# A change to a kernel

A Trainium2 kernel in raw Bass. Each change is traced through the code before it is run; then its result is given, and at the end why.

## The inputs

From the reference program:

~~~python
kernel_name = 'mk_pixart_seq_d4_seqx_r8_2be6e0'
~~~

The reference program's inputs, by name, type and shape:

~~~text
x: float32 [8, 56, 128]
ctx_1024: float32 [8, 1500, 128]
cond_1024: float32 [8, 128]
L0_xcond_Wq: float32 [128, 128]
L0_xcond_bq: float32 [128]
L0_xcond_Wkv: float32 [128, 256]
L0_xcond_bkv: float32 [256]
L0_xcond_Wp: float32 [128, 128]
L0_xcond_bp: float32 [128]
L0_xcond_Wss_q: float32 [128, 256]
L0_xcond_bss_q: float32 [256]
L0_xcond_Wss_kv: float32 [128, 256]
L0_xcond_bss_kv: float32 [256]
L1_xcond_ln_gamma: float32 [128]
L1_xcond_ln_beta: float32 [128]
L1_xcond_Wq: float32 [128, 128]
L1_xcond_Wk: float32 [128, 128]
L1_xcond_Wv: float32 [128, 128]
L1_xcond_router_W: float32 [384, 3]
L1_xcond_router_b: float32 [3]
L1_xcond_e_w1: float32 [3, 384, 256]
L1_xcond_e_b1: float32 [3, 256]
L1_xcond_e_w2: float32 [3, 256, 128]
L1_xcond_e_b2: float32 [3, 128]
L1_xcond_gate_w1: float32 [384, 128]
L1_xcond_gate_b1: float32 [128]
L1_xcond_gate_w2: float32 [128, 128]
L1_xcond_gate_b2: float32 [128]
L1_xcond_out_w: float32 [128, 128]
L1_xcond_out_b: float32 [128]
L2_xcond_W_mod: float32 [128, 768]
L2_xcond_b_mod: float32 [768]
L2_xcond_W_qkv: float32 [128, 384]
L2_xcond_b_qkv: float32 [384]
L2_xcond_W_proj: float32 [128, 128]
L2_xcond_b_proj: float32 [128]
L2_xcond_W_qc: float32 [128, 128]
L2_xcond_b_qc: float32 [128]
L2_xcond_W_kvc: float32 [128, 256]
L2_xcond_b_kvc: float32 [256]
L2_xcond_W_cproj: float32 [128, 128]
L2_xcond_b_cproj: float32 [128]
L2_xcond_W_mlp1: float32 [128, 512]
L2_xcond_b_mlp1: float32 [512]
L2_xcond_W_mlp2: float32 [512, 128]
L2_xcond_b_mlp2: float32 [128]
L3_xcond_adaln_w: float32 [128, 768]
L3_xcond_adaln_b: float32 [768]
L3_xcond_qkv_w: float32 [128, 384]
L3_xcond_qkv_b: float32 [384]
L3_xcond_sa_proj_w: float32 [128, 128]
L3_xcond_sa_proj_b: float32 [128]
L3_xcond_q_w: float32 [128, 128]
L3_xcond_q_b: float32 [128]
L3_xcond_kv_w: float32 [128, 256]
L3_xcond_kv_b: float32 [256]
L3_xcond_ca_proj_w: float32 [128, 128]
L3_xcond_ca_proj_b: float32 [128]
L3_xcond_fc1_w: float32 [128, 512]
L3_xcond_fc1_b: float32 [512]
L3_xcond_fc2_w: float32 [512, 128]
L3_xcond_fc2_b: float32 [128]
~~~

## The kernel

This version passes the check below. Parts that the changes do not touch are left out, as marked.

~~~python
from contextlib import ExitStack
import concourse.bass as bass
import numpy as np
from concourse import mybir
F32 = mybir.dt.float32
BF16 = mybir.dt.bfloat16
ALU = mybir.AluOpType
ACT = mybir.ActivationFunctionType
AX = mybir.AxisListType
B, LQ, D = 8, 56, 128
S = 1500
NH, HD = 16, 8
NT = B * LQ
NC = 12
CK = S // NC
KB = 500
NJ = S // KB
CJ = KB // CK
# ... lines 19 to 21 left out
PAIRS = NH // 2
# ... lines 23 to 28 left out
OW = HD + 1
# ... lines 30 to 34 left out
RING = 3
# ... lines 36 to 93 left out
KEPT = 4
CONSTS = 7
BUFFERS = 2
# ... lines 97 to 102 left out
        self.sem, self.names, self.at = sem, names, 0
# ... lines 104 to 109 left out
class Periods:
# ... lines 111 to 113 left out
        self.at = 0
    def start(self, eng, batches):
        self.has = {d: batches.get(d) is not None for d in (-1, 0, 1, 2)}
        self.at = 0
# ... lines 118 to 124 left out
        self.at = i + 1
# ... lines 126 to 130 left out
        assert self.at in (0, len(self.names)), (self.at, self.names)
# ... lines 132 to 140 left out
    for plan, at in last.items():
# ... lines 142 to 149 left out
def later_periods(body, eng, after_first=None):
# ... lines 151 to 162 left out
def pixart_program(nc, ctx_nat, ctx_T, x_T, cond_T, weights, vectors, identity, out):
    ctx = ExitStack()
    with ctx:
# ... lines 166 to 192 left out
        own_val = sb("own_val", [LQ, B, NH, OW])
# ... lines 194 to 202 left out
        max_sb = sb("max_sb", [D, PAIRS, NJ])
# ... lines 204 to 218 left out
        ring_ps = pb("ring_ps", [D, RING, 512])
# ... lines 220 to 253 left out
        ev_t = T(6)
        logit = (q_t, k_t, o_t)
        hidden = [T(9), T(10), T(11), T(13), scratch(0), scratch(1)]
        curve = [T(8), T(14), scratch(2), scratch(3), scratch(4), scratch(5)]
        def settle(eng):
            eng.sem_inc(settled, 1)
        def slot_rows(slot):
            return slice(FIRST_ROW + slot, FIRST_ROW + slot + 15 * ROW_STEP + 1, ROW_STEP)
# ... lines 262 to 269 stand in the diff
                        sp.dma_start(qstack[slot_rows(slot), 0:PAIRS * B * QB]
                                     .rearrange("r (p k) -> r p k", p=PAIRS),
                                     qpart_sb[:, part, :, :, :].rearrange("r b e q -> r (b e q)"))\
                            .then_inc(stacked, 16)
        def stack_keys(sp, src, part, u, cols, stacked):
            for slot, (kpart, _) in enumerate(SLOTS):
                if kpart == part:
                    sp.dma_start(kstack[slot_rows(slot), u, :, cols], src[:, part, cols])\
                        .then_inc(stacked, 16)
        class Heads:
            def __init__(self, tag, wkey, wval, bkey, bval, hat, modulated=False):
                self.tag, self.wkey, self.wval, self.bkey, self.bval = tag, wkey, wval, bkey, bval
                self.hat, self.modulated = hat, modulated
                J = range(NJ)
                mm = [f"M{j}.{p}" for j in J for p in range(PAIRS)]
                self.mm = mm
                T3 = [f"T{j}" for j in J] if hat else []
                if hat:
                    beside = {0: mm[0:2], 1: ["OT", *T3, mm[2]], 2: ["OTT", "K0"], 3: mm[3:5], 4: ["K1", *mm[5:7]],
                              5: mm[7:10], 6: mm[10:12], 7: ["K2", *mm[12:14]], 8: mm[14:17], 9: mm[17:19],
                              10: mm[19:22], 11: mm[22:24]}
                else:
                    beside = {0: mm[0:1], 1: ["K0", "OT", mm[1]], 2: ["OTT", mm[2]], 3: ["K1", *mm[3:5]], 4: mm[5:7],
                              5: ["K2", *mm[7:9]], 6: mm[9:12], 7: mm[12:14], 8: mm[14:17], 9: mm[17:19],
                              10: mm[19:22], 11: mm[22:24]}
# ... lines 295 to 298 left out
                pe += ["V0", f"PV{NPV - 1}", "V1", "MTa", "MTb", "V2"]
                act = []
                for c in range(NC):
                    act += [f"E{c}", *(T3 if c == 1 else [])]
                    for j in J:
                        if f"K{j}" in beside.get(c, []):
                            act += [f"k0.{j}", f"K{j}"]
                act += ["V0", "V1", "shift1", "V2"]
                read = {"OT": ["sum0", "sum1", "norm0", "norm1"], "OTT": ["OTT"], **{m: [m] for m in mm}}
                dve = ["O", *[r for n in pe for r in read.get(n, [])], "maxall", "maxb", "part0", "part1", "shift0"]
                pool = (["deps", "dpow", "norm", "hat0", "hat1", "hat2"] if hat else []) + [f"{s}{j}" for j in J for s in ("rest", "k1.", "k2.")]
                LEAD = {"S": 0, "P": 0, "E": 0, "O": -1, "s": -1, "n": -1, "T": 2, "K": 2, "V": 2, "k": 2, "h": 2, "r": 2, "d": 2}
# ... lines 311 to 316 stand in the diff
                    mine = of_context[eng]
                    return n in mine if isinstance(mine, tuple) else n[0] in mine
                self.context = context
                self.plans = {}
                for eng, order in self.orders.items():
                    for which in (False, True):
                        steps = [(n, lead(n)) for n in order if context(eng, n) == which]
                        kind = "context" if which else "attention"
                        self.plans[eng, which] = Periods(sem(f"{tag}_{eng}_{kind}_done"), steps) if steps else None
                self.loaded = [sem(f"{tag}_contextT_loaded{u}") for u in range(2)] if not hat else None
                self.nat_loaded = [sem(f"{tag}_context_loaded{u}") for u in range(2)] if hat else None
                self.stacked = [[sem(f"{tag}_keys_stacked{u}_columns{j}") for j in J] for u in range(2)]
                self.qstacked = sem(f"{tag}_queries_stacked")
                self.rows_clear = sem(f"{tag}_rows_clear")
                self.reader = {}
                for j in J:
                    self.reader |= {f"T{j}": ("act", f"T{j}"), f"K{j}": ("act", f"K{j}"), f"V{j}": ("act", f"V{j}")}
                for m in mm:
# ... lines 335 to 347 stand in the diff
            def at(self, eng, name, d=0):
                return self.plans[eng, self.context(eng, name)], name, d
            def after(self, eng, name, n):
                plan = self.at(eng, name)[0]
                return plan.sem, plan.after(name, n)
            def done(self, eng, ins, name):
                self.at(eng, name)[0].done(ins, name)
            def ring_read(self, name):
                bank, lead = self.bank[name], self.lead(name)
                last = self.users.get(bank)
                self.users[bank] = (name, lead)
# ... lines 359 to 382 stand in the diff
                def emit(name, batch, prev, cur, nxt):
                    n, u, half = batch
                    free = self.ring_read(name) if name in self.bank else []
                    ps = ring_ps[:, self.bank[name], :] if name in self.bank else None
                    if name[0] == "T":
                        wait_steps(pe, n, self.at("pool", f"hat{name[1:]}"), *free)
                        j = int(name[1:])
                        for c in range(CJ):
                            last = pe.transpose(ps[:, c * CK:(c + 1) * CK], hat_sb[:, j * CJ + c, :],
                                                ident[0:CK, 0:CK])
                    elif name[0] == "K":
# ... lines 394 to 399 left out
                    elif name[0] == "V":
                        j = int(name[1:])
                        wait_steps(pe, n, *free)
                        for c in range(CJ):
                            k0 = (j * CJ + c) * CK
                            last = pe.matmul(ps[0:CK, c * D:(c + 1) * D], self.context_T(u)[:, k0:k0 + CK], self.wval,
                                             start=True, stop=True)
                    elif name[0:2] == "MT":
                        wait_steps(pe, n, self.at("dve", "part1"), *free)
                        for i in range(4):
                            last = pe.transpose(ps[0:2, i * D:(i + 1) * D],
                                                maxparts[:, i + (4 if name == "MTb" else 0), :], ident[:, :])
                    elif name[0] == "M":
                        j, p = (int(t) for t in name[1:].split("."))
                        if p == 0:
                            pe.wait_ge(self.stacked[u][j], REPLICA * (half + 1))
                        if name == self.mm[0]:
                            pe.wait_ge(self.qstacked, REPLICA)
# ... lines 418 to 421 left out
                    elif name[0] == "S":
# ... lines 423 to 426 left out
                        elif prev:
# ... lines 428 to 434 left out
                    elif name[0] == "P":
                        k = int(name[2:])
                        wait_steps(pe, n, self.at("act", f"E{2 * k + 1}"),
                                   *([self.at("act", "V2")] if k == 0 else []),
                                   *([self.at("dve", "O", -1)] if k == 0 and prev else []))
# ... lines 440 to 465 left out
                return emit
            def act_step(self, act):
                def emit(name, batch, prev, cur, nxt):
                    n, u, half = batch
                    ps = ring_ps[:, self.bank[name], :] if name in self.bank else None
                    if name[0] == "T":
# ... lines 472 to 475 left out
                        if self.modulated:
# ... lines 477 to 481 left out
                    elif name[0] in "kK":
                        j = int(name[-1])
                        cols, src = slice(j * KB, (j + 1) * KB), ring_ps[:, self.bank[f"K{j}"], 0:KB]
                        if name[0] == "k":
                            act.wait_ge(*self.after("pe", f"K{j}", n))
                            if nxt:
                                act.wait_ge(self.stacked[1 - u][j], REPLICA * (half + 1 if u else half))
# ... lines 489 to 493 left out
                    elif name[0] == "V":
# ... lines 495 to 500 left out
                    elif name[0] == "E":
                        c = int(name[1:])
                        need = [self.at("pe", f"S{c}")]
                        if c < PROBS and prev:
# ... lines 505 to 510 left out
                    else:
                        act.wait_ge(*self.after("pe", "MTb", n))
# ... lines 513 to 515 left out
                return emit
            def shift(self, half, n):
                rows = ring_ps[0:2, self.bank[("MTa", "MTb")[half]], :].rearrange("r (p k) -> r p k", p=4)[:, :, 0:QB]
                dst = qstack[SHIFT_ROW:SHIFT_ROW + 2, 0:PAIRS * B * QB].rearrange("r (p k) -> r p k", p=PAIRS)
                return dst[:, 4 * half:4 * half + 4, bass.ds(n * QB, QB)], rows
            def dve_step(self, dve):
                def view(base, off, dims):
                    return bass.AP(tensor=base.tensor, offset=base.offset + off, ap=[list(base.ap[0])] + dims)
                def emit(name, batch, prev, cur, nxt):
                    n, u, half = batch
                    ps_ot = ring_ps[0:LQ, self.bank["OT"], :]
                    if name[0] == "M":
                        j, p = (int(t) for t in name[1:].split("."))
                        dve.wait_ge(*self.after("pe", name, n))
                        ins = dve.tensor_reduce(max_sb[:, p, j:j + 1], ring_ps[:, self.bank[name], 0:KB], AX.X, ALU.max)
                    elif name == "maxall":
                        dve.wait_ge(*self.after("dve", self.mm[-1], n))
# ... lines 533 to 542 left out
                    elif name == "shift0":
                        dve.wait_ge(*self.after("pe", "MTa", n))
# ... lines 545 to 564 left out
                    elif name == "OTT":
                        dve.wait_ge(*self.after("pe", "OTT", n))
                        ins = dve.tensor_scalar(by_batch(o_t)[:, n, :], ring_ps[:, self.bank["OTT"], 0:LQ], self.bval,
                                                None, ALU.add)
                    self.done("dve", ins, name)
                return emit
            def pool_step(self, pool):
                def emit(name, batch, prev, cur, nxt):
                    n, u, half = batch
                    if name == "deps":
                        if nxt:
                            pool.wait_ge(*self.after("pool", f"hat{NJ - 1}", n - 1))
                        pool.wait_ge(stats_kept, STATS_AT[n] + 1 if self.modulated and isinstance(n, int) else B)
                        settle(pool)
                        ins = pool.tensor_tensor(norm_now[:, 2, :], ctx_mv[:, n, :, 1],
                                                 eps_keys[:, 0 if self.modulated else 1, :], ALU.add)
# ... lines 581 to 586 left out
                    elif name[0:3] == "hat":
                        j = int(name[3:])
                        if j == 0:
                            pool.wait_ge(*self.after("pool", "norm", n))
                            pool.wait_ge(self.nat_loaded[u], NAT_DMAS * (half + 1))
                            if nxt:
                                pool.wait_ge(*self.after("pe", f"T{NJ - 1}", n - 1))
# ... lines 594 to 597 left out
                    else:
# ... lines 599 to 601 left out
                        if name[0] == "r":
                            pool.wait_ge(*self.after("act", f"K{j}", n))
                            ins = pool.tensor_tensor(rest, rest, part_sb[:, 0, cols], ALU.subtract)
                        elif name[1] == "1":
                            pool.wait_ge(*self.after("pool", f"rest{j}", n))
                            settle(pool)
                            ins = pool.tensor_copy(part_sb[:, 1, cols], rest)
                        else:
                            pool.wait_ge(*self.after("pool", f"k1.{j}", n))
                            ins = pool.tensor_tensor(part_sb[:, 2, cols], rest, part_sb[:, 1, cols], ALU.subtract)
                    self.done("pool", ins, name)
                return emit
# ... lines 614 to 620 stand in the diff
                pool.memset(qstack[SHIFT_ROW:SHIFT_ROW + 2, :].bitcast(F32), 0.0).then_inc(self.rows_clear, 1)
                pool.wait_ge(self.rows_clear, 1)
            def later(self, eng, engine, after_first=None):
                emit = self.emitter(eng)(engine)
                later_periods(lambda *batches: self.run(eng, engine, emit, *batches), engine, after_first)
            def load_nat(self, sp, n, u):
                load_context(sp, nat_sb[:, u, :, :], n, self.nat_loaded[u])
            def load_T(self, sp, n, u):
                sp.dma_start(self.context_T(u), ctx_T[n]).then_inc(self.loaded[u], 16)
            def sync_batch(self, sp, before, this):
                n, u, half = this
                last = isinstance(n, int) and n == B - 1
                if before and not last:
                    if self.hat:
                        sp.wait_ge(*self.after("pool", f"hat{NJ - 1}", before[0]))
                        self.load_nat(sp, n + 1, 1 - u)
                    else:
                        sp.wait_ge(*self.after("pe", f"V{NJ - 1}", before[0]))
                        self.load_T(sp, n + 1, 1 - u)
                for j in range(NJ):
# ... lines 641 to 643 left out
                    for part, (eng, name) in enumerate((("act", "k0"), ("pool", "k1"), ("pool", "k2"))):
                        sp.wait_ge(*self.after(eng, f"{name}.{j}", n))
                        stack_keys(sp, part_sb, part, u, slice(j * KB, (j + 1) * KB), self.stacked[u][j])
# ... lines 647 to 660 left out
        class Own:
# ... lines 662 to 667 left out
            def tensor(self, pe, x_ready, meanwhile, meanwhile_read):
                s = self.s
                x_ready(pe)
# ... lines 671 to 674 left out
                meanwhile(0)
                meanwhile(1)
# ... lines 677 to 698 left out
                def pair(i, more):
                    pe.wait_ge(s["normed"], i + 1)
                    for r in range(2):
                        pe.wait_ge(s["probs"], 2 * i + r + 1)
                        for h in range(NH):
                            last = pe.matmul(oacc_ps[0:LQ, (r * NH + h) * OW:(r * NH + h + 1) * OW],
                                             prob_sb[0:LQ, r, h * LQ:(h + 1) * LQ], own_val[:, 2 * i + r, h, :],
# ... lines 706 to 716 left out
                meanwhile(2)
# ... lines 718 to 722 left out
            def scalar(self, act, meanwhile):
                s = self.s
                act.wait_ge(s["values_made"], 1)
                for i in range(2):
                    act.copy(own_val[:, 4 * i:4 * i + 4, :, 0:HD],
                             score_ps[0:LQ, 0, i, :].rearrange("p (b h k) -> p b h k", b=4, k=HD))\
                        .then_inc(s["values_in"], 1)
                meanwhile(0)
                meanwhile(1)
# ... lines 732 to 734 left out
                meanwhile(2)
# ... lines 736 to 773 left out
            def sync(self, sp, queries_ready, keys_ready, buffers_free):
                s = self.s
                buffers_free(sp)
                stack_queries(sp, queries_ready, s["queries_stacked"])
                for part in range(3):
                    keys_ready(sp, part)
                    stack_keys(sp, kpart_sb, part, 1, slice(0, NT), s["keys_stacked"])
# ... lines 781 to 785 left out
        class Evidence:
            def __init__(self):
# ... lines 788 to 793 left out
                self.bank = {"PT0": 0, "PT1": 1, "U": 2}
# ... lines 795 to 798 left out
            def scores(self):
                return score_ps[0:LQ, :, :, :].rearrange("p a b c -> p (a b) c")[:, 0:NJ, 0:KB]
            def tensor(self, pe, before):
                P, A, V, G = self.pe, self.act, self.dve, self.pool
                before(pe)
                def body(cur, nxt):
                    P.start(pe, {0: cur, 1: nxt})
                    if cur:
                        n, u, half = cur
                        pe.wait_ge(V.sem, V.after("rec", n))
                        settle(pe)
                        for i in range(2):
                            for c in range(6):
                                k0 = (6 * i + c) * CK
                                last = pe.transpose(ring_ps[0:CK, self.bank[f"PT{i}"], c * LQ:(c + 1) * LQ],
                                                    self.probs(u)[:, k0:k0 + CK], ident[0:LQ, 0:LQ])
                            P.done(last, f"PT{i}")
                    if nxt:
                        n, u, half = nxt
                        pe.wait_ge(self.loaded[u], 16 * (half + 1))
                        pe.wait_ge(G.sem, G.after("q", n))
                        for j in range(NJ):
# ... lines 821 to 823 left out
                    if cur:
                        n, u, half = cur
                        pe.wait_ge(A.sem, A.after("PT1", n))
                        pe.wait_ge(self.nat_loaded[u], NAT_DMAS * (half + 1))
                        for c in range(NC):
                            pe.matmul(ring_ps[:, self.bank["U"], 0:LQ], nat_sb[0:CK, u, c, :],
                                      hat_sb[:, c, 0:LQ], start=(c == 0), stop=(c == NC - 1))
                        P.done(pe.matmul(ring_ps[:, self.bank["U"], 64:64 + LQ], s_rec[:, 0:1].broadcast_to([LQ, D]),
# ... lines 832 to 834 left out
            def scalar(self, act):
                P, A, V = self.pe, self.act, self.dve
                def body(cur, nxt):
                    A.start(act, {0: cur, 1: nxt})
                    if cur:
                        n, u, half = cur
                        for i in range(2):
                            act.wait_ge(P.sem, P.after(f"PT{i}", n))
                            src = ring_ps[0:CK, self.bank[f"PT{i}"], 0:6 * LQ].rearrange("p (c q) -> p c q", q=LQ)
                            A.done(act.copy(hat_sb[:, 6 * i:6 * i + 6, 0:LQ], src), f"PT{i}")
                    if nxt:
                        n, u, half = nxt
                        act.wait_ge(V.sem, V.after("max", n))
                        A.done(act.activation(self.probs(u).rearrange("p (j k) -> p j k", j=NJ), self.scores(),
# ... lines 849 to 851 left out
            def vector(self, dve):
                P, A, V = self.pe, self.act, self.dve
                def body(cur, nxt):
                    V.start(dve, {0: cur, 1: nxt})
                    if cur:
                        n, u, half = cur
                        dve.wait_ge(A.sem, A.after("E", n))
                        V.done(dve.reciprocal(s_rec[:, :], s_sum[:, u, :]), "rec")
                    if nxt:
                        n, u, half = nxt
                        dve.wait_ge(P.sem, P.after("S", n))
                        V.done(dve.tensor_reduce(s_max[:, u, :], self.scores(), AX.XY, ALU.max, negate=True), "max")
                    if cur:
                        n, u, half = cur
                        dve.wait_ge(P.sem, P.after("U", n))
                        V.done(dve.tensor_copy(sum_rep[:, :], ring_ps[:, self.bank["U"], 64:64 + LQ]), "rep")
                        dve.wait_ge(V.sem, V.after("rep", n))
                        V.done(dve.tensor_tensor(by_batch(o_t)[:, n, :], ring_ps[:, self.bank["U"], 0:LQ], sum_rep[:, :],
                                                 ALU.mult), "U")
                    V.end()
                periods(dve, body)
            def gpsimd(self, pool, before):
                P, G = self.pe, self.pool
                before(pool)
                def body(cur, nxt):
                    G.start(pool, {0: cur, 1: nxt})
                    if nxt:
                        n, u, half = nxt
                        if cur:
                            pool.wait_ge(P.sem, P.after("S", cur[0]))
# ... lines 882 to 885 left out
            def sync(self, sp):
                P = self.pe
# ... lines 888 to 890 left out
                def body(cur, nxt):
                    if not cur or isinstance(cur[0], int) and cur[0] >= B - 2:
                        return
                    n, u, half = cur
# ... lines 895 to 899 left out
        class Dense:
            def __init__(self, tag, products, curves, values, banks=None):
                self.banks = banks or [ring_ps[:, i, 0:NT] for i in range(RING)]
# ... lines 903 to 905 left out
                self.pool = Ticks(sem(f"{tag}_pool_done"), [v.replace(".vs", ".rs") for v in values if v.endswith(".vs")])
                self.products = products
            def ps(self, name):
                return self.banks[self.pe.names.index(name) % len(self.banks)]
            def bank_free(self, pe, name):
                i = self.pe.names.index(name) - len(self.banks)
                if i >= 0:
                    _, reader, step = self.products[i]
                    plan = self.act if reader == "act" else self.dve
                    pe.wait_ge(plan.sem, plan.after(step))
            def product(self, pe, name, pairs, out=None):
                self.bank_free(pe, name)
                for k, (lhsT, rhs) in enumerate(pairs):
                    last = pe.matmul(self.ps(name) if out is None else out, lhsT, rhs, start=(k == 0),
                                     stop=(k == len(pairs) - 1))
                self.pe.done(last, name)
            @staticmethod
            def ln_products(t):
                return [(f"{t}.mean", "dve", f"{t}.xc"), (f"{t}.var", "dve", f"{t}.vs"), (f"{t}.rep", "dve", f"{t}.xh")]
# ... lines 925 to 942 stand in the diff
                    last = pe.matmul(self.ps(f"{t}.rep")[:, c * TOK:(c + 1) * TOK],
                                     tok_rstd[:, c:c + 1].broadcast_to([TOK, D]), ident[0:TOK, 0:TOK],
                                     start=True, stop=True)
                self.pe.done(last, f"{t}.rep")
            def ln_pool(self, pool, t):
                pool.wait_ge(self.dve.sem, self.dve.after(f"{t}.vs"))
                self.pool.done(pool.tensor_tensor(tok_rstd[:, :], tok_var[:, :], minus_half[:, :], ALU.pow), f"{t}.rs")
            def step(self, dve, ins, name):
                self.dve.done(ins, name)
                dve.wait_ge(self.dve.sem, self.dve.after(name))
            def ln_dve(self, dve, t, eps, after_sums=None, after_variances=None):
                dve.wait_ge(self.pe.sem, self.pe.after(f"{t}.mean"))
                self.step(dve, dve.tensor_tensor(xc_t, x_t, self.ps(f"{t}.mean"), ALU.subtract), f"{t}.xc")
# ... lines 956 to 958 left out
                dve.wait_ge(self.pe.sem, self.pe.after(f"{t}.var"))
                self.step(dve, dve.tensor_scalar(tok_var[:, :], self.ps(f"{t}.var")[0:TOK, 0:4], eps, None, ALU.add),
                          f"{t}.vs")
                if after_variances:
                    after_variances()
                dve.wait_ge(self.pe.sem, self.pe.after(f"{t}.rep"))
                self.step(dve, dve.tensor_tensor(xh_t, xc_t, self.ps(f"{t}.rep"), ALU.mult), f"{t}.xh")
            def split(self, dve, x, parts, t):
                self.step(dve, dve.tensor_copy(parts[0], x), f"{t}.0")
# ... lines 968 to 975 stand in the diff
                        self.act.done(act.copy(qpart_sb[half, part, :, e, :], by_batch(qsplit_sb[half, part, :])),
                                      f"b{part}{e}")
            def modulate(self, dve, scale, shift, t):
                self.step(dve, dve.tensor_tensor(by_batch(xh_t), by_batch(xh_t), mod(scale), ALU.mult), f"{t}.scaled")
                self.step(dve, dve.tensor_tensor(by_batch(xh_t), by_batch(xh_t), mod(shift), ALU.add), f"{t}.shifted")
            def gated(self, dve, y, gate, t):
                self.step(dve, dve.tensor_tensor(by_batch(y), by_batch(y), mod(gate), ALU.mult), f"{t}.gated")
# ... lines 983 to 989 stand in the diff
                    "q", *[f"q.{s}" for s in "0r12"], "mods1", "scales1"],
                   [score_ps[:, a, b, 0:NT] for a in range(2) for b in range(2)])
        att0 = Heads("att0", w("L0_Wkv", 0, 0, 128), w("L0_Wkv", 0, 128, 128), vec("L0_bkv", 0), vec("L0_bkv", 1),
                     hat=True, modulated=True)
        d1 = Dense("d1", [("proj", "dve", "x"), *L.ln_products("ln"), ("q", "dve", "q"), ("qk", "dve", "qk"),
                         ("anchors", "dve", "anchors")],
                   [], ["x", *L.ln_values("ln"), "nx", "q", "qk", "anchors"])
        evi = Evidence()
# ... lines 998 to 1002 left out
        d2 = Dense("d2", [("ev", "dve", "ev"), *[(f"l{e}", "dve", f"l{e}") for e in range(E_N)],
# ... lines 1004 to 1024 left out
        d_mid = {l: Dense(f"dm{l}", [("proj", "dve", "y"), *L.ln_products("ln"), ("q", "dve", "q")], BLOCKS,
                          ["y", "y.gated", "y.x", *L.ln_values("ln"), "q", *[f"q.{s}" for s in "0r12"]]) for l in ("L2", "L3")}
        J4 = range(4)
        def end_part(l, follow):
            return Dense(f"de{l}", [("proj", "dve", "x"), *L.ln_products("ln"), *[(f"u{j}", "dve", f"u{j}") for j in J4],
                                    ("y", "dve", "y"), *(own_products("own") if follow else [])],
                         [*[f"sq{j}" for j in J4], *[f"t{j}" for j in J4], *(BLOCKS if follow else [])],
                         ["x", *L.ln_values("ln"), "m.scaled", "m.shifted",
# ... lines 1033 to 1035 left out
        def own_pe(d, pe, l, x_ready):
            d.ln_pe(pe, "own", x_ready)
# ... lines 1038 to 1065 left out
        def ready(d, name):
            return lambda eng, part="": eng.wait_ge(d.dve.sem, d.dve.after(f"{name}{part}"))
        def queries_ready(d):
            return lambda eng, part: eng.wait_ge(d.act.sem, d.act.after(f"b{part}1"))
        a0, a2, a3 = att0, att_ctx["L2"], att_ctx["L3"]
        own2, own3 = att_own["L2"], att_own["L3"]
        buffers_ready = sem("buffers_ready")
        def key_stack(u):
            return kstack[:, u, :, :].rearrange("p a k -> p (a k)").bitcast(F32)
        queries_cleared = sem("query_buffers_cleared")
# ... lines 1076 to 1093 left out
        block = ctx.enter_context(nc.Block())
        @block.sync
        def _(sp):
            sp.dma_start(x_t, x_T).then_inc(loaded_x, 16)
            a0.load_nat(sp, 0, 0)
            sp.wait_ge(loaded_early, 32)
            a0.load_nat(sp, 1, 1)
            sp.wait_ge(loaded_w0, 16)
            for n in range(2, 7):
# ... lines 1103 to 1110 stand in the diff
            a0.sync_later(sp)
            w1 = W_AT["L1_Wq"][0]
            sp.wait_ge(stats_kept, B)
            sp.dma_start(w_sb[:, w1:W_L3], weights[:, w1:W_L3]).then_inc(loaded_w1, 16)
            sp.wait_ge(*a0.after("pe", f"S{NC - 1}", B - 1))
            evi.sync(sp)
            sp.wait_ge(*last_output(evi))
            a2.sync_load(sp)
            own2.sync(sp, queries_ready(d2), ready(d2, "k."), ready(d2, "own.xc"))
# ... lines 1120 to 1122 left out
            stack_queries(sp, queries_ready(d_mid["L2"]), a2.qstacked)
# ... lines 1124 to 1126 left out
            own3.sync(sp, queries_ready(d_end["L2"]), ready(d_end["L2"], "k."), lambda eng: None)
            own3.sync_shifts(sp)
            a3.sync_batch(sp, None, (0, 0, 0))
            stack_queries(sp, queries_ready(d_mid["L3"]), a3.qstacked)
# ... lines 1131 to 1136 left out
        def _(pool):
            pool.memset(mean_mat[:, :], 1.0 / D).then_inc(consts_ready, 1)
            pool.memset(minus_half[:, :], -0.5).then_inc(consts_ready, 1)
            pool.memset(minus_half_keys[:, :], -0.5).then_inc(consts_ready, 1)
            pool.memset(minus_one_keys[:, :], -1.0).then_inc(consts_ready, 1)
            pool.memset(bf16_ones[:, :], TWO_ONES).then_inc(consts_ready, 1)
            for i, eps in enumerate((1e-5, 1e-6)):
                pool.memset(eps_keys[:, i, :], eps).then_inc(consts_ready, 1)
            pool.wait_ge(consts_ready, CONSTS)
# ... lines 1146 to 1157 stand in the diff
                        lambda eng: eng.wait_ge(evi.pool.sem, evi.pool.after("q", B - 1)))
            d2.ln_pool(pool, "own")
            a2.first_context("pool", pool)
            a2.clear_rows(pool, own2.s["scores"])
            d_mid["L2"].ln_pool(pool, "ln")
            a2.later("pool", pool)
            own3.gpsimd(pool, lambda eng: eng.wait_ge(*a2.after("pe", f"S{NC - 1}", B - 1)),
                        lambda eng: eng.wait_ge(*a2.after("pool", f"k2.{NJ - 1}", B - 1)))
            for t in ("ln", "own"):
                d_end["L2"].ln_pool(pool, t)
            a3.first_context("pool", pool)
            a3.clear_rows(pool, own3.s["scores"])
            d_mid["L3"].ln_pool(pool, "ln")
            a3.later("pool", pool)
            d_end["L3"].ln_pool(pool, "ln")
        @block.tensor
        def _(pe):
            pe.wait_ge(consts_ready, CONSTS)
            d = d0
            def modulations(which, step):
                for i, (_, name, _, j) in enumerate(MODS[which]):
                    last = pe.matmul(d0.ps(step)[:, i * B:(i + 1) * B], w(name, 0, j * D, D), cond_silu[:, :],
                                     start=True, stop=True)
                d0.pe.done(last, step)
            def first_modulations():
                pe.wait_ge(loaded_w0, 16)
                pe.wait_ge(d0.dve.sem, d0.dve.after("silu"))
                modulations(MODS_L0, "mods0")
# ... lines 1186 to 1199 stand in the diff
            pe.wait_ge(loaded_w1, 16)
            d.product(pe, "proj", [(w("L0_Wp"), o_t)])
            d.ln_pe(pe, "ln", "x")
            pe.wait_ge(d.dve.sem, d.dve.after("nx"))
            d.product(pe, "q", [(w("L1_Wq"), xh_t)])
            pe.wait_ge(d.dve.sem, d.dve.after("q"))
            d.product(pe, "qk", [(w("L1_WkT"), k_t)])
            pe.wait_ge(d.dve.sem, d.dve.after("ln.xh"))
# ... lines 1208 to 1231 left out
            own2.tensor(pe, ready(d2, "own.k"), lambda i: a2.first_context("pe", pe, i),
                        lambda i: pe.wait_ge(*a2.after("act", ("T2", "K2", "V2")[i], 0)))
            for l in ("L2", "L3"):
# ... lines 1235 to 1237 left out
                d.ln_pe(pe, "ln", "y.x")
                pe.wait_ge(d.dve.sem, d.dve.after("ln.xh"))
                d.product(pe, "q", [(w(nm["q"]), xh_t)])
                pe.wait_ge(d.dve.sem, d.dve.after("q"))
                att_ctx[l].later("pe", pe)
# ... lines 1243 to 1245 left out
                d.ln_pe(pe, "ln", "x")
# ... lines 1247 to 1251 left out
                if l == "L2":
# ... lines 1253 to 1255 left out
                    own3.tensor(pe, ready(d, "own.k"), lambda i: a3.first_context("pe", pe, i),
                                lambda i: i and pe.wait_ge(*a3.after("act", ("", "K2", "V2")[i], 0)))
        @block.scalar
        def _(act):
            d = d0
# ... lines 1261 to 1268 left out
            act.wait_ge(consts_ready, CONSTS)
            def fill(to, source, scale):
                return act.activation(to, source.broadcast_to([to.shape[0], to.shape[1]]), ACT.Copy, scale=scale)
            fill(qstack[:, :].bitcast(F32), mean_mat[:, 0:1], 0.0).then_inc(queries_cleared, 1)
            fill(qpart_sb[:, :, :, :, :].rearrange("p a b e q -> p (a b e q)").bitcast(F32), mean_mat[:, 0:1], 0.0)\
                .then_inc(queries_cleared, 1)
            act.wait_ge(buffers_ready, 1)
            fill(key_stack(0)[SHIFT_ROW:SHIFT_ROW + 2, :], bf16_ones[:, :], 1.0).then_inc(keys_cleared, 1)
# ... lines 1277 to 1285 stand in the diff
            fill(key_stack(1)[SHIFT_ROW:SHIFT_ROW + 2, :], bf16_ones[:, :], 1.0).then_inc(keys_cleared, 1)
            a0.later("act", act)
            evi.scalar(act)
            d = d2
            act.wait_ge(d.dve.sem, d.dve.after("gu"))
            d.act.done(act.activation(T(12), T(8), ACT.Tanh, scale=0.5), "gt")
            for e in range(E_N):
                act.wait_ge(d.dve.sem, d.dve.after(f"d{e}"))
                d.act.done(act.activation(logit[e], logit[e], ACT.Exp), f"p{e}")
            act.wait_ge(d.pe.sem, d.pe.after("g2"))
            d.act.done(act.activation(T(12), d.ps("g2"), ACT.Tanh, scale=0.25, bias=vec("L1_gate_b2", 0, half=True)),
                       "gt2")
            for i, (e, r) in enumerate(H):
# ... lines 1299 to 1304 stand in the diff
                att_ctx[l].later("act", act)
                d = d_end[l]
                for j in J4:
                    act.wait_ge(d.dve.sem, d.dve.after(f"u{j}"))
                    d.act.done(act.activation(scratch(j), T(8 + j), ACT.Square, scale=GELU_CUBE ** 0.5), f"sq{j}")
                for j in J4:
                    act.wait_ge(d.dve.sem, d.dve.after(f"in{j}"))
                    d.act.done(act.activation(scratch(j), scratch(j), ACT.Tanh, scale=GELU_IN), f"t{j}")
                if l == "L2":
                    d.to_blocks(act)
                    own3.scalar(act, lambda i: a3.first_context("act", act, i))
        @block.vector
        def _(dve):
            d = d0
# ... lines 1319 to 1323 left out
            def statistics(n):
                k = STATS_AT[n]
                if n < 2:
                    dve.wait_ge(a0.nat_loaded[n], NAT_DMAS)
                else:
                    dve.wait_ge(stats_loaded[n], NAT_DMAS)
                buffer = stats_buffer(n) if n >= 2 else nat_sb[0:CK, n, :, :]
                if k:
                    dve.wait_ge(stats_kept, k)
                for c in range(NC):
                    last = dve.bn_stats(bn_tmp[:, c, :], buffer[:, c, :])
                last.then_inc(stats_done, 1)
                dve.wait_ge(stats_done, k + 1)
                for c in range(NC):
                    last = dve.bn_aggr(ctx_mv[:, n, c, :], bn_tmp[:, c, :])
                last.then_inc(stats_kept, 1)
            def modulations(which, scales, step):
                n = which.stop - which.start
                dve.wait_ge(d0.pe.sem, d0.pe.after(f"mods{step}"))
                d0.step(dve, dve.scalar_tensor_tensor(
                    mod_sb[:, which, :], d0.ps(f"mods{step}")[:, 0:n * B].rearrange("p (m b) -> p m b", b=B), 0.5,
                    vec_sb[:, which].unsqueeze(2).broadcast_to([D, n, B]), ALU.mult, ALU.add), f"mods{step}")
                d0.step(dve, dve.tensor_scalar(mod_sb[:, scales, :], mod_sb[:, scales, :], 1.0, None, ALU.add),
                        f"scales{step}")
            def after_sums():
                dve.wait_ge(d.act.sem, d.act.after("tanh"))
                d.step(dve, dve.scalar_tensor_tensor(cond_silu[:, :], cond_t[:, :], 1.0, cond_sb[:, :],
                                                     ALU.add, ALU.mult), "silu")
                statistics(0)
            def after_variances():
                dve.wait_ge(loaded_early, 32)
# ... lines 1355 to 1373 stand in the diff
            d.ln_dve(dve, "ln", 1e-5)
            d.step(dve, dve.tensor_scalar(xh_t, xh_t, vec("L1_ln_gamma"), vec("L1_ln_beta"), ALU.mult, ALU.add), "nx")
            dve.wait_ge(d.pe.sem, d.pe.after("q"))
            d.step(dve, dve.tensor_copy(k_t, d.ps("q")), "q")
            dve.wait_ge(d.pe.sem, d.pe.after("qk"))
            d.step(dve, dve.tensor_scalar(q_t, d.ps("qk"), D ** -0.5, None, ALU.mult), "qk")
            dve.wait_ge(d.pe.sem, d.pe.after("anchors"))
            for k, (_, _, bias, j) in enumerate(ANCHORED):
# ... lines 1382 to 1425 left out
            for l in ("L2", "L3"):
# ... lines 1427 to 1430 left out
                d.ln_dve(dve, "ln", 1e-6)
# ... lines 1432 to 1434 left out
                att_ctx[l].later("dve", dve)
# ... lines 1436 to 1438 left out
                d.ln_dve(dve, "ln", 1e-6)
# ... lines 1440 to 1487 left out
~~~

## The check

Each version is built for the chip and then run in the instruction-level simulator with its race detector on. The run must end, and the outputs must be finite and agree with the reference within bounds. A version can fail by a data race, a semaphore race, a deadlock, NaN or inf, wrong values, a read of memory that it has not written, or a refusal by the build. The simulator fills memory that was never written with NaN and refuses most reads of bytes that still belong to an earlier tile.

## Change 1, to the kernel above

~~~diff
--- before.py
+++ after.py
@@ -262,8 +262,8 @@
         def load_context(sp, to, n, loaded):
             sp.dma_start(to[0:NAT_SPLIT, :, :], ctx_nat[n, 0:NAT_SPLIT]).then_inc(loaded, 16)
             sp.dma_start(to[NAT_SPLIT:CK, :, :], ctx_nat[n, NAT_SPLIT:CK]).then_inc(loaded, 16)
-        def stack_queries(sp, ready, stacked):
-            for part in range(3):
+        def stack_queries(sp, ready, stacked, parts=range(3)):
+            for part in parts:
                 ready(sp, part)
                 for slot, (_, qpart) in enumerate(SLOTS):
                     if qpart == part:
@@ -311,6 +311,13 @@
                 def lead(n):
                     return 2 if n == "norm" else 1 if n in ("shift0", "shift1") else LEAD.get(n[0], 1)
                 self.lead = lead
+                V3 = [f"V{j}" for j in J]
+                if modulated:
+                    fill = [*mm[0:8], "T0", *mm[8:10], "T1", *mm[10:12], "T2", "K0", *mm[12:16], "K1", *mm[16:20], "K2",
+                            *mm[20:24], "V0", "V1", "MTa", "MTb", "V2"]
+                else:
+                    fill = [*T3, "K0", "K1", "K2", *V3, *mm, "MTa", "MTb"]
+                self.fill = fill
                 self.orders = {"pe": pe, "act": act, "dve": dve, "pool": pool}
                 of_context = {"pe": "TKV", "act": "TkKV", "dve": (), "pool": "dnhrk"}
                 def context(eng, n):
@@ -335,13 +342,18 @@
                     self.reader[m] = ("dve", m)
                 self.reader |= {"MTa": ("dve", "shift0"), "MTb": ("act", "shift1"), "OT": ("dve", "norm1"),
                                 "OTT": ("dve", "OTT")}
-                self.bank, at, kept = {}, 0, []
-                for n in [n for n in pe if n in self.reader]:
-                    while at % RING in kept[:1]:
+                def ring_banks(order):
+                    banks, at, kept = {}, 0, []
+                    for n in [n for n in order if n in self.reader]:
+                        while at % RING in kept[:1]:
+                            at += 1
+                        banks[n] = at % RING
+                        kept = [banks[n]] * KEPT if n[0] == "K" and n != "K0" else kept[1:]
                         at += 1
-                    self.bank[n] = at % RING
-                    kept = [self.bank[n]] * KEPT if n[0] == "K" and n != "K0" else kept[1:]
-                    at += 1
+                    return banks
+                self.steady_bank = ring_banks(pe)
+                self.fill_bank = {**self.steady_bank, **ring_banks(fill)}
+                self.bank = self.steady_bank
                 self.users = {}
             def context_T(self, u):
                 return ctxT_sb[:, :] if self.hat else nat_sb[:, u, :, :].rearrange("p c k -> p (c k)")[:, 0:S]
@@ -359,24 +371,25 @@
                 if last is None:
                     return []
                 return [self.at(*self.reader[last[0]], last[1] - lead)]
-            def run(self, eng, engine, emit, prev, cur, nxt, far, third=None):
+            def run(self, eng, engine, emit, prev, cur, nxt, far, only=None, starts=True, ends=True):
                 batches = {-1: prev, 0: cur, 1: nxt, 2: far}
                 first = not nxt and far
+                filling = nxt and not cur and not prev
+                self.bank = self.fill_bank if filling else self.steady_bank
                 plans = [self.plans[eng, c] for c in ((True,) if first else (False, True))]
                 plans = [p for p in plans if p]
-                if not third:
+                if starts:
                     for plan in plans:
                         plan.start(engine, batches)
                 if eng == "pe":
-                    if first and not third:
+                    if first and starts:
                         self.users = {}
                     elif not first:
                         self.users = {b: (n, d - 1) for b, (n, d) in self.users.items()}
-                for name in self.orders[eng]:
-                    if self.at(eng, name)[0] in plans and batches[self.lead(name)] and \
-                            (third is None or name[0] in ("T", "kK", "V")[third]):
+                for name in self.fill if filling and eng == "pe" else self.orders[eng]:
+                    if self.at(eng, name)[0] in plans and batches[self.lead(name)] and (only is None or only(name)):
                         emit(name, batches[self.lead(name)], prev, cur, nxt)
-                if third in (None, 2):
+                if ends:
                     for plan in plans:
                         plan.end()
             def pe_step(self, pe):
@@ -614,7 +627,10 @@
             def emitter(self, eng):
                 return {"pe": self.pe_step, "act": self.act_step, "dve": self.dve_step, "pool": self.pool_step}[eng]
             def first_context(self, eng, engine, third=None):
-                self.run(eng, engine, self.emitter(eng)(engine), None, None, None, (0, 0, 0), third)
+                only = None if third is None else lambda name: name[0] in ("T", "kK", "V")[third]
+                self.first_part(eng, engine, only, third in (None, 0), third in (None, 2))
+            def first_part(self, eng, engine, only, starts=False, ends=False):
+                self.run(eng, engine, self.emitter(eng)(engine), None, None, None, (0, 0, 0), only, starts, ends)
             def clear_rows(self, pool, own_scores):
                 pool.wait_ge(own_scores, B)
                 pool.wait_ge(*self.after("pool", f"k2.{NJ - 1}", 0))
@@ -925,18 +941,18 @@
             @staticmethod
             def ln_values(t):
                 return [f"{t}.xc", f"{t}.sq", f"{t}.vs", f"{t}.xh"]
-            def ln_pe(self, pe, t, x_ready, meanwhile=None):
+            def ln_pe(self, pe, t, x_ready, after_var=None):
                 if x_ready:
                     pe.wait_ge(self.dve.sem, self.dve.after(x_ready))
                 self.product(pe, f"{t}.mean", [(mean_mat[:, :], x_t)])
-                if meanwhile:
-                    meanwhile()
                 pe.wait_ge(self.dve.sem, self.dve.after(f"{t}.sq"))
                 self.bank_free(pe, f"{t}.var")
                 for c in range(4):
                     last = pe.matmul(self.ps(f"{t}.var")[0:TOK, c:c + 1], T(6)[:, c * TOK:(c + 1) * TOK],
                                      mean_mat[:, 0:1], start=True, stop=True)
                 self.pe.done(last, f"{t}.var")
+                if after_var:
+                    after_var()
                 pe.wait_ge(self.pool.sem, self.pool.after(f"{t}.rs"))
                 self.bank_free(pe, f"{t}.rep")
                 for c in range(4):
@@ -968,8 +984,8 @@
                 self.step(dve, dve.tensor_tensor(T(6), x, parts[0], ALU.subtract), f"{t}.r")
                 self.step(dve, dve.tensor_copy(parts[1], T(6)), f"{t}.1")
                 self.step(dve, dve.tensor_tensor(parts[2], T(6), parts[1], ALU.subtract), f"{t}.2")
-            def to_blocks(self, act):
-                for part in range(3):
+            def to_blocks(self, act, parts=range(3)):
+                for part in parts:
                     act.wait_ge(self.dve.sem, self.dve.after(f"q.{'012'[part]}"))
                     for e in range(2):
                         half = slice(64 * e, 64 * e + 64)
@@ -983,7 +999,7 @@
                 self.step(dve, dve.tensor_tensor(x_t, x_t, y, ALU.add), f"{t}.x")
         L = Dense
         BLOCKS = [f"b{part}{e}" for part in range(3) for e in range(2)]
-        d0 = Dense("d0", [("ln.mean", "dve", "ln.xc"), ("mods0", "dve", "mods0"), ("ln.var", "dve", "ln.vs"),
+        d0 = Dense("d0", [("ln.mean", "dve", "ln.xc"), ("ln.var", "dve", "ln.vs"), ("mods0", "dve", "mods0"),
                           ("ln.rep", "dve", "ln.xh"), ("q", "dve", "q"), ("mods1", "dve", "mods1")],
                    ["tanh", *BLOCKS],
                    ["ln.xc", "ln.sq", "silu", "ln.vs", "half", "fold", "mods0", "scales0", "ln.xh", "m.scaled", "m.shifted",
@@ -1103,8 +1119,6 @@
                 load_context(sp, stats_buffer(n), n, stats_loaded[n])
             sp.wait_ge(keys_cleared, 1)
             a0.sync_batch(sp, None, (0, 0, 0))
-            sp.wait_ge(queries_cleared, 1)
-            stack_queries(sp, queries_ready(d0), a0.qstacked)
             sp.wait_ge(stats_done, STATS_AT[2] + 1)
             load_context(sp, stats_buffer(7), 7, stats_loaded[7])
             sp.wait_ge(keys_cleared, 3)
@@ -1146,12 +1160,11 @@
             pool.memset(kstack[:, 0, :, :].bitcast(F32), 0.0).then_inc(buffers_ready, 1)
             pool.wait_ge(buffers_ready, 1)
             d0.ln_pool(pool, "ln")
-            a0.first_context("pool", pool)
-            pool.memset(own_val[:, :, :, :], 1.0).then_inc(buffers_ready, 1)
-            pool.wait_ge(buffers_ready, 2)
             pool.wait_ge(queries_cleared, 1)
             pool.sem_inc(a0.rows_clear, 1)
+            a0.first_context("pool", pool)
             a0.later("pool", pool)
+            pool.memset(own_val[:, :, :, :], 1.0).then_inc(buffers_ready, 1)
             d1.ln_pool(pool, "ln")
             evi.gpsimd(pool, ready(d1, "qk"))
             own2.gpsimd(pool, lambda eng: eng.wait_ge(*last_output(evi)),
@@ -1186,14 +1199,14 @@
                 pe.wait_ge(loaded_early, 32)
             pe.wait_ge(loaded_x, 16)
             d.ln_pe(pe, "ln", None, first_modulations)
-            a0.first_context("pe", pe, 0)
             pe.wait_ge(d.dve.sem, d.dve.after("m.shifted"))
             d.product(pe, "q", [(w("L0_Wq"), xh_t)])
+            a0.first_context("pe", pe, 0)
             a0.first_context("pe", pe, 1)
-            a0.first_context("pe", pe, 2)
             pe.wait_ge(loaded_wm, 16)
             d.bank_free(pe, "mods1")
             modulations(MODS_LATER, "mods1")
+            a0.first_context("pe", pe, 2)
             a0.later("pe", pe)
             d = d1
             pe.wait_ge(*last_output(att0))
@@ -1277,9 +1290,11 @@
             act.wait_ge(d.dve.sem, d.dve.after("scales0"))
             act.wait_ge(values_cleared, VALUES)
             a0.first_context("act", act, 0)
-            a0.first_context("act", act, 1)
             act.wait_ge(queries_cleared, 2)
-            d.to_blocks(act)
+            for j in range(NJ):
+                a0.first_part("act", act, lambda name, j=j: name in (f"k0.{j}", f"K{j}"))
+                d.to_blocks(act, (j,))
+                stack_queries(act, queries_ready(d), a0.qstacked, (j,))
             a0.first_context("act", act, 2)
             fill(key_stack(1), mean_mat[:, 0:1], 0.0).then_inc(keys_cleared, 1)
             act.wait_ge(keys_cleared, 2)
@@ -1299,6 +1314,7 @@
                 act.wait_ge(d.dve.sem, d.dve.after(f"u{e}{r}"))
                 d.act.done(act.activation(curve[i], hidden[i], ACT.Tanh, scale=0.5), f"t{e}{r}")
             d.to_blocks(act)
+            act.wait_ge(buffers_ready, BUFFERS)
             own2.scalar(act, lambda i: a2.first_context("act", act, i))
             for l in ("L2", "L3"):
                 d_mid[l].to_blocks(act)
@@ -1355,19 +1371,18 @@
                 d.step(dve, dve.tensor_scalar(vec_half[:, :], vec_sb[:, :], 0.5, None, ALU.mult), "half")
                 d.step(dve, dve.tensor_tensor(fold_sb[:, :], ident[:, 0:64], ident[:, 64:D], ALU.add), "fold")
                 modulations(MODS_L0, SCALES_L0, 0)
-                statistics(1)
             dve.wait_ge(loaded_cond, 16)
             dve.wait_ge(loaded_x, 16)
             d.ln_dve(dve, "ln", 1e-5, after_sums, after_variances)
             d.modulate(dve, "L0.scale_q", "L0.shift_q", "m")
-            statistics(2)
             dve.wait_ge(d.pe.sem, d.pe.after("q"))
             d.step(dve, dve.tensor_scalar(q_t, d.ps("q"), vec("L0_bq"), HD ** -0.5, ALU.add, ALU.mult), "q")
             d.split(dve, q_t, [qsplit_sb[:, i, :] for i in range(3)], "q")
+            for n in (1, 2, 3):
+                statistics(n)
             modulations(MODS_LATER, SCALES_LATER, 1)
-            for n in (3, 4, 5):
-                statistics(n)
-            a0.later("dve", dve, lambda: [statistics(n) for n in (6, 7)])
+            statistics(4)
+            a0.later("dve", dve, lambda: [statistics(n) for n in (5, 6, 7)])
             d = d1
             dve.wait_ge(d.pe.sem, d.pe.after("proj"))
             d.step(dve, dve.scalar_tensor_tensor(x_t, d.ps("proj"), vec("L0_bp"), x_t, ALU.add, ALU.add), "x")
~~~

### Trace

1. Hunks, in order.
   - `stack_queries` and `to_blocks` gain a `parts` argument.
   - `Heads` gains `V3` and `self.fill`, a PE order, in a modulated and an unmodulated form.
   - `ring_banks` yields `steady_bank` and `fill_bank` over the three banks of `ring_ps`.
   - `run` picks the bank map, takes `only/starts/ends`, and lets PE walk `self.fill` in the filling period.
   - `first_context` is split and `first_part` added.
   - `ln_pe` runs its callback after var; the d0 product list swaps `mods0` and `ln.var`.
   - SP loses the a0 `stack_queries`; ACT gains it per part (`qstack`, `a0.qstacked`).
   - Pool moves the `own_val` memset after `a0.later` and increments `rows_clear` earlier; ACT adds `wait_ge(buffers_ready, BUFFERS)`.
   - PE moves the first-context thirds around `q` and `mods1`; DVE moves `statistics(1..5)`.

2. d0 product order. The banks are the four of `score_ps`: mean 0, var 1, mods0 2, rep 3, q 0, mods1 1. `bank_free` for q waits on `ln.xc`, and for mods1 on `ln.vs`, because `products[i]` is indexed by the new list. Could `first_modulations` after var stall the LN? It waits on `silu`, which DVE does in `after_sums`, and DVE's next need is `ln.var`, already issued by PE. DVE then does `ln.vs`, half, fold, mods0, scales0, which is the printed value order. Pool computes `ln.rs` from `ln.vs`. This closes.

3. ACT's new loop for j = 0..2: `first_part` emits `k0.j`, `K{j}`, then `to_blocks(act, (j,))`, then the DMAs of part j. `first_context(act, 0)` starts the plan and third 2 ends it; the names run T0..T2, k0.0, K0, k0.1, K1, k0.2, K2, V0..V2, the order of `act` without E and shift1. The DMA is issued on the ACT queue, which the Trainium skill's DMA page lists as an HWDGE issuer. Its source `qpart_sb` is guarded by ACT's own wait on `b{part}1`, a completion semaphore, and `qstack` by `act.wait_ge(queries_cleared, 2)`. `q.0` comes from DVE after PE's `q`, which PE now issues before the T third. No cycle here.

4. `own_val`. Pool's second increment of `buffers_ready` now follows `a0.later`. Its first writer after the memset is `act.copy(own_val[...])` in `own2.scalar`, and `act.wait_ge(buffers_ready, BUFFERS)` with BUFFERS = 2 stands just before it. The ones columns read by PE come after those copies by way of `values_in`, subject to omitted PE lines. The copies themselves are ordered.

5. Statistics. The sequence is still 0,1,2,...,7, so each `dve.wait_ge(stats_kept, k)` is met if `STATS_AT` counts in that order; its definition is left out. Pool `deps` for batch 1 waits for `STATS_AT[1] + 1`, which DVE reaches before `a0.later`. DVE's waits there are on loads and on `mods1`, and PE issues `mods1` after its K third, which needs Pool hats of batch 0 and ACT's reads only. Closes.

6. Modulated fill in a0, first period of `later` (nxt = batch 0, far = batch 1). PE order: M0.0..M0.7, T0, M1.0, M1.1, T1, ..., V0, V1, MTa, MTb, V2. Per plan the names keep their old relative order: context T0,T1,T2,K0,K1,K2,V0,V1,V2; attention M0.0..M2.7, MTa, MTb. ACT's order in the same period is T0..T2, k0/K by j, V0, V1, shift1, V2. shift1 waits on MTb, which PE issues before V2; matched. So a0's fill does not cross ACT's order.

7. Does the bank change between filling and steady periods break the ring? `self.users` carries (name, lead) per bank and is decremented at each period, so the period after the fill waits on the fill's actual users. The second period has prev None, and `elif prev` and `and prev` are build-time branches, so a loop body with prev set must be a separate emission. The body of `later_periods` is left out, so this is only likely.

8. Unmodulated fill: `[*T3, "K0", "K1", "K2", *V3, *mm, "MTa", "MTb"]`. Here all three V precede the M matmuls and MTb. ACT still walks `self.orders["act"]`, since the substitution reads `self.fill if filling and eng == "pe"`. ACT's tail is `["V0", "V1", "shift1", "V2"]`. In the filling period shift1 has lead 1 (batch 0) and V2 lead 2 (batch 1), and both batches exist, so both are emitted in that order. Can PE reach MTb without ACT's V2?

9. Banks by hand for a2; the printed `("T2", "K2", "V2")[i]` in a2's wait suggests that it has T steps.
   - T0 0, T1 1, T2 2, K0 0, K1 1 (kept [1]*4), K2 2 (kept [2]*4).
   - V0 0, V1 1. Position 5 would be bank 2, which is kept, so V2 takes bank 0, leaving kept [2].
   - M0.0 takes bank 1, M0.1 bank 2, M0.2 bank 0.

   M0.2 therefore follows V2 in bank 0. `ring_read("M0.2")` finds (V2, 2) and returns `self.at("act", "V2", 2 - 1)`: ACT's V2 of batch n+1 = 1. Without T steps the positions shift by three, a whole turn, so the same banks result.

10. Following the wait. PE at M0.2 needs ACT V2 of batch 1. ACT is in order on its queue and V2 stands behind shift1, whose code is `act.wait_ge(*self.after("pe", "MTb", n))` with n = 0. PE's MTb is after M2.7, hence after M0.2. PE waits on ACT's V2, ACT waits on PE's MTb: a closed cycle. The consuming lines of the M branch (418 to 421) are left out, but `free` is computed for every name in the bank map and can serve only as those waits.

11. Could a2 or a3 escape this branch? Only att0 is printed with `modulated=True`; the construction of `att_ctx` is left out. The Pool expressions `... if self.modulated and isinstance(n, int) else B` and `eps_keys[:, 0 if self.modulated else 1, :]` show a hat form without modulation, and `a2.later` and `a3.later` both start with a filling period. The old PE order ended `"V1", "MTa", "MTb", "V2"`, matching ACT, so the cycle is new.

12. Weighing. The a0 prologue changes (ACT-issued stacking, moved memset, reordered products) close on their waits. The unmodulated fill order crosses ACT's unchanged order and stops PE and ACT on every schedule in the first `later` period of a2, a wait that no other engine can satisfy. No certain fault is found before that point. The forecast is a hang.

Verdict before the run: it deadlocks (chance of passing: 5 in 100).

### Result

The version deadlocked.

~~~text
DeadlockException: Deadlock detected!
simulate(): machine quiescent with 6 timeline(s) still parked — deadlock:
  Core 0: ACT waits for PE, PE waits for ACT.
  The program has branches, so an instruction said to be still to come may never run.
  Core 0: ACT is stuck at I-10693 (EventSemaphore, just before kernel.py:527): att2_pe_attention_done (Sem174) is 3 and must be >= 46. PE I-5161 (Matmult, kernel.py:433) would add 3, but comes 1 instruction after I-5160, where PE is stuck; 273 more instructions would add to it.
  Core 0: PE is stuck at I-5160 (EventSemaphore, just before kernel.py:433): att2_act_context_done (Sem177) is 23 and must be >= 24. ACT I-10697 (TensorCopy, kernel.py:513) would add 1, but comes 3 instructions after I-10693, where ACT is stuck; 48 more instructions would add to it.
  Core 0: DVE is stuck at I-12836 (EventSemaphore, just before kernel.py:543): att2_pe_attention_done (Sem174) is 3 and must be >= 6. PE I-5161 (Matmult, kernel.py:433) would add 3, but comes 1 instruction after I-5160, where PE is stuck; 273 more instructions would add to it.
  Core 0: SP is stuck at I-557 (EventSemaphore, just before kernel.py:277): att2_pe_attention_done (Sem174) is 3 and must be >= 56. PE I-5161 (Matmult, kernel.py:433) would add 3, but comes 1 instruction after I-5160, where PE is stuck; 273 more instructions would add to it.
  ... the rest is left out
~~~

## Trying a fix

Steps 8 to 10 found this: PE, before M0.2, needs ACT's V2 of batch 1 (att2_act_context_done, 23 of 24), while ACT's shift1 needs MTb (att2_pe_attention_done, 3 of 46). In the unmodulated `fill`, V2 must follow MTb, as ACT's order requires.

~~~diff
--- before.py
+++ after.py
@@ -317,5 +317,5 @@
                             *mm[20:24], "V0", "V1", "MTa", "MTb", "V2"]
                 else:
-                    fill = [*T3, "K0", "K1", "K2", *V3, *mm, "MTa", "MTb"]
+                    fill = [*T3, "K0", "K1", "K2", *V3[:-1], *mm, "MTa", "MTb", V3[-1]]
                 self.fill = fill
                 self.orders = {"pe": pe, "act": act, "dve": dve, "pool": pool}
~~~

Recounting the ring puts V0, M0.0 and MTa in bank 0, V1, M0.1 and MTb in bank 1, K2, M0.2, M2.7 and V2 in bank 2. No M then waits on ACT's V2, and V2 waits only on DVE's M2.7. Both plans keep their name order. The remaining risk is a later fault that the stop hid, such as the moved `own_val` memset or the next period's left-out emission; the passed att0 phase makes that small. Chance of passing: 88 in 100.

The patched version passed the check.

The run confirms that with `V3[-1]` after `"MTb"` the whole program ends with values inside the bounds, so nothing that the first stop hid fails this check; it was not run on a chip. The patch cures the fault. The sentence before the patch that V2 must follow MTb was too strict: the cycle needs a PE step that comes before or at MTb and reuses the bank of V2. With three banks in turn, V2 just before MTa would not close it either. The patch gives up one part of the change: V2 of the coming batch no longer runs ahead of the M products, while V0 and V1 still do. Every unmodulated `Heads` shares this line.

## Why change 1 failed

Two in-order engines must not cross their waits: a PE step that reuses a bank must not wait on an ACT step that is queued behind an ACT wait on that PE step or a later one. The two orders may differ where no wait, for a bank or for data, crosses in this way. The rule comes from the code, where `ring_read` turns each bank reuse into a wait and ACT keeps its own order. Before the change PE walked `pe`, which ends in `"V1", "MTa", "MTb", "V2"`, so no step up to MTb waited on the V2 of that period. A chip would hang too: the waits are real semaphores, and the Trainium skill's hang page names unsatisfiable waits as a cause (not run).

The trace in hindsight. The forecast of a hang was right, and steps 8 to 10 decided it. Step 9's "Position 5" is a slip: counted from T0 at 0, that position is K2's, and V2 would stand at 8; that is bank 2 as well, so its banks are right. Step 10 leaned on the left-out M branch for the use of `free`, step 11 on the left-out `att_ctx` construction, and step 7 on the left-out body of `later_periods`. The count that PE awaits settles that a2 is a hat form: 12 context names a batch give 24, while a form without T steps has 9 and would give 18. Reaching att2 showed that a0's modulated fill and the prologue of steps 2, 3, 5 and 6 do not deadlock. The failing run said nothing of the values; the patched version passed with all those parts in place, step 4's moved memset and its wait on `buffers_ready` included.

To carry over. When one engine's issue order in a pipeline period is changed, recompute the ring banks and compare the new order with the unchanged order of each engine that frees them, looking for a bank reuse that waits on a step queued behind a wait on the reordered engine's later step.
